# Ordering of the GpSimd instruction stream around the cross-half value copies in a four-stage attention pipeline written in raw Bass

A Trainium2 kernel in raw Bass, reviewed for correctness before it was run.

## The reference

~~~python
import numpy as np
import jax
import jax.numpy as jnp
def _softmax(x, axis=-1):
    return jax.nn.softmax(x, axis=axis)
def _gelu(x):
    return jax.nn.gelu(x, approximate=True)
def _silu(x):
    return jax.nn.silu(x)
def _sigmoid(x):
    return jax.nn.sigmoid(x)
def _layernorm(x, axis=-1, eps=1e-05):
    m = jnp.mean(x, axis=axis, keepdims=True)
    v = jnp.var(x, axis=axis, keepdims=True)
    return (x - m) / jnp.sqrt(v + eps)
def _scatter_add(tgt, idx, src, axis=0):
    return tgt.at[idx].add(src)
def _segment_sum(src, seg, n):
    return jax.ops.segment_sum(src, seg, n)
kernel_name = 'mk_rec_standalone_d1_rec_r8_585824'
def setup_inputs(seed: int=0):
    np.random.seed(seed)
    _w = jnp.asarray
    def _rec_inputs():
        import jax
        import jax.numpy as jnp
        _rk = jax.random.key(seed)
        r_x = -0.000154596 + 0.999967 * jax.random.normal(jax.random.fold_in(_rk, 1), (2048, 64, 128), jnp.float32)
        return r_x
    r_x = _rec_inputs()
    def _L0_rec_setup():
        import jax, jax.numpy as jnp
        import numpy as np
        B, F, E = (2048, 64, 128)
        ATT_D, HEADS = (32, 4)
        def _split_heads(t):
            b, f, _ = t.shape
            return t.reshape(b, f, HEADS, ATT_D).transpose(2, 0, 1, 3)
        key = jax.random.key(seed)
        k0, k1, k2, k3, k4 = jax.random.split(key, 5)
        return {'x': jax.random.normal(k0, (B, F, E), dtype=jnp.float32), 'W_query': jax.random.normal(k1, (E, ATT_D * HEADS), dtype=jnp.float32) * 0.05, 'W_key': jax.random.normal(k2, (E, ATT_D * HEADS), dtype=jnp.float32) * 0.05, 'W_value': jax.random.normal(k3, (E, ATT_D * HEADS), dtype=jnp.float32) * 0.05, 'W_res': jax.random.normal(k4, (E, ATT_D * HEADS), dtype=jnp.float32) * 0.05}
    _L0_rec_all = _L0_rec_setup()
    _L0_rec_in = {k: v for k, v in _L0_rec_all.items() if k in ('W_query', 'W_key', 'W_value', 'W_res')}
    del _L0_rec_all
    return {'r_x': r_x, 'L0_rec_W_query': _L0_rec_in['W_query'], 'L0_rec_W_key': _L0_rec_in['W_key'], 'L0_rec_W_value': _L0_rec_in['W_value'], 'L0_rec_W_res': _L0_rec_in['W_res']}
def reference(r_x, L0_rec_W_query, L0_rec_W_key, L0_rec_W_value, L0_rec_W_res):
    import jax
    import jax.numpy as jnp
    def _L0_rec_ref(x, W_query, W_key, W_value, W_res):
        import jax, jax.numpy as jnp
        import numpy as np
        B, F, E = (2048, 64, 128)
        ATT_D, HEADS = (32, 4)
        def _split_heads(t):
            b, f, _ = t.shape
            return t.reshape(b, f, HEADS, ATT_D).transpose(2, 0, 1, 3)
        q = _split_heads(jnp.einsum('bfe,ed->bfd', x, W_query))
        k = _split_heads(jnp.einsum('bfe,ed->bfd', x, W_key))
        v = _split_heads(jnp.einsum('bfe,ed->bfd', x, W_value))
        scores = jnp.einsum('hbqd,hbkd->hbqk', q, k)
        attn = jax.nn.softmax(scores, axis=-1)
        out = jnp.einsum('hbqk,hbkd->hbqd', attn, v)
        out = out.transpose(1, 2, 0, 3).reshape(x.shape[0], x.shape[1], HEADS * ATT_D)
        out = out + jnp.einsum('bfe,ed->bfd', x, W_res)
        return jax.nn.relu(out)
    y = _L0_rec_ref(r_x, L0_rec_W_query, L0_rec_W_key, L0_rec_W_value, L0_rec_W_res)
    return y
_drawn_inputs = setup_inputs
def setup_inputs(seed=0):
    import zlib
    import numpy as np
    out = dict(_drawn_inputs(seed))
    spreads = {}
    factors = {}
    for name, (base, spread) in spreads.items():
        noise = np.random.default_rng([zlib.crc32(name.encode()), seed]).standard_normal(out[name].shape)
        drawn = base * np.exp(spread * noise) if base else spread * noise
        out[name] = jnp.asarray(drawn.astype(out[name].dtype))
    for name, factor in factors.items():
        out[name] = (out[name] * factor).astype(out[name].dtype)
    return out
~~~

## The kernel before

This version failed with a data race:

~~~text
RaceCondition: Serialization hazard (Pool instruction with Q7 core 4 reading SBUF partitions 64-79 then Pool instruction with Q7 core 0 reading SBUF partitions 64-79): the earlier instruction is Pool instruction #15 and engine Pool is only synchronized with Pool instructions through #13 when the current instruction issues; two Q7 cores both reading, or both writing, the same 16 SBUF partitions at the same time can corrupt data and hang the Pool engine (seen on trn2 hardware). Make the Pool engine wait for the earlier instruction's completion before it issues the current one.
Earlier instruction:
I-1863 :  PL TensorTensor wait:S[xhi_ready]>=4 out=[dt.float32r@x_lo3_set:[[512, 128], [1, 512]]] in=[dt.float32@x_t_set+512:[[1024, 128], [1, 512]], dt.float32@x_hi3_set:[[512, 128], [1, 512]]] op=AluOpType.subtract  update:S[xlo_ready]++1
Current instruction:
I-1865 :  PL TensorCopy wait:S[vr_ready]>=2 out=[dt.float32@v_other0_set:[[264, 64], [1, 264]]] in=[dt.float32@vr0_set+67584:[[1056, 64], [528, 2], [1, 132]]]  update:S[v_moved]++1
~~~

~~~python
from contextlib import ExitStack
import concourse.bass as bass
from concourse import mybir
F32 = mybir.dt.float32
F32R = mybir.dt.float32r
ALU = mybir.AluOpType
ACT = mybir.ActivationFunctionType
AX_X = mybir.AxisListType.X
P = 128
HEADS = 4
D = 32
F = 64
BLK = 32
PAIRS = 2
SEQS = 2
TILES = 4
HALF = 2
BANK = 512
TOK = TILES * P
HTOK = HALF * P
VW = D + 1
RING = 4
def attention_program(nc, x, w_query, w_key, w_value, w_res, out):
    B, _, E = x.shape
    COLS = HEADS * D
    assert E == P and COLS == P and x.shape[1] == F and F * SEQS == P
    N = B // (SEQS * TILES)
    assert N * SEQS * TILES == B and N % RING == 0 and N > 2 * RING
    x_blocks = x.rearrange("(n u s) (g t) (b i) -> n b t (u s g) i", u=TILES, s=SEQS, t=BLK, i=BLK)
    out_bodies = out.rearrange("(n u s) f e -> n (s f) u e", u=TILES, s=SEQS)
    with ExitStack() as ctx:
        def sb(name, shape, dt=F32):
            return ctx.enter_context(nc.sbuf_tensor(name, shape, dt))
        def banks(name, n=1):
            return ctx.enter_context(nc.psum_tensor(name, [P, n * BANK], F32))
        def sem(name):
            return ctx.enter_context(nc.semaphore(name))
        ident = sb("ident", [P, P])
        w_raw = sb("w_raw", [P, 4, COLS])
        w_hi = sb("w_hi", [P, 4, COLS], F32R)
        w_lo = sb("w_lo", [P, 4, COLS], F32R)
        x_in = sb("x_in", [P, 2, TOK])
        x_t = sb("x_t", [P, 2, TOK])
        x_hi = [sb(f"x_hi{n}", [P, TOK], F32R) for n in range(RING)]
        x_lo = [sb(f"x_lo{n}", [P, TOK], F32R) for n in range(RING)]
        y = sb("y", [P, RING, TILES, COLS])
        member = sb("member", [P, 2])
        q = sb("q", [P, TOK])
        k_diag = sb("k_diag", [P, 2, TOK])
        vr = [sb(f"vr{n}", [P, 2, 4, HALF, PAIRS, VW]) for n in range(RING)]
        v_other = [sb(f"v_other{n}", [P, 2, HALF, PAIRS, VW]) for n in range(RING)]
        row_max = sb("row_max", [P, PAIRS * TILES * 2])
        shifted = sb("shifted", [P, PAIRS, TILES, 2, F])
        probs = sb("probs", [P, PAIRS, TILES, 2, F])
        probs_t = [sb(f"probs_t{n}", [P, 2, HALF * PAIRS, P]) for n in range(2)]
        inv_sum = sb("inv_sum", [P, 2, TILES * PAIRS])
        attn = sb("attn", [P, 2, TILES, HEADS, D])
        ps_s, ps_o = banks("ps_s", PAIRS), banks("ps_o", 2)
        ps_q, ps_k, ps_vr, ps_pt = banks("ps_q"), banks("ps_k"), banks("ps_vr"), banks("ps_pt")
        w_loaded = sem("w_loaded")
        x_loaded = [sem(f"x_loaded{n}") for n in range(2)]
        y_stored = [sem(f"y_stored{n}") for n in range(2)]
        ident_zero, ident_ready = sem("ident_zero"), sem("ident_ready")
        ones_ready, member_zero, member_ready = sem("ones_ready"), sem("member_zero"), sem("member_ready")
        whi_ready, wlo_ready = sem("whi_ready"), sem("wlo_ready")
        xt_done, xhi_ready, xlo_ready = sem("xt_done"), sem("xhi_ready"), sem("xlo_ready")
        k_done, q_done, q_ready = sem("k_done"), sem("q_done"), sem("q_ready")
        s_done, max_ready, shifted_ready, probs_ready = sem("s_done"), sem("max_ready"), sem("shifted_ready"), sem("probs_ready")
        o_done, inv_ready, attn_ready, y_ready = sem("o_done"), sem("inv_ready"), sem("attn_ready"), sem("y_ready")
        k_ready, v_moved = sem("k_ready"), sem("v_moved")
        vr_done, vr_ready = sem("vr_done"), sem("vr_ready")
        pt_done, pt_ready, sum_ready = sem("pt_done"), sem("pt_ready"), sem("sum_ready")
        block = ctx.enter_context(nc.Block())
        def run(step):
            for i in range(N + 4):
                step(i, i % RING)
        def run_looped(engine, step):
            for i in range(RING):
                step(i, i)
            with engine.Fori(1, N // RING - 1) as ring:
                for n in range(RING):
                    step(ring * RING + n, n)
            for i in range(N - RING, N + 3):
                step(i, i % RING)
        def has(i):
            return not isinstance(i, int) or 0 <= i < N
        def halves(i, a):
            return i * 2 + a + 1
        def dma_count(i, n, each):
            return (i - n % 2) * (8 * each) + 16 * each
        @block.sync
        def _(sp):
            def load(i, n):
                for b in range(E // BLK):
                    sp.dma_start(x_in[b * BLK:(b + 1) * BLK, n % 2].rearrange("t (c i) -> t c i", i=BLK),
                                 x_blocks[i, b]).then_inc(x_loaded[n % 2], 16)
            def step(i, n):
                if has(i + 5):
                    sp.wait_ge(xt_done, i + 4)
                    load(i + 5, n + 1)
                if has(i - 4):
                    sp.wait_ge(y_ready, i - 3)
                    sp.dma_start(out_bodies[i - 4], y[:, n]).then_inc(y_stored[n % 2], 16)
            for i in range(5):
                if i >= 2:
                    sp.wait_ge(xt_done, i - 1)
                load(i, i)
            run(step)
            for n in range(2):
                sp.wait_ge(y_stored[n], 8 * N)
        @block.gpsimd
        def _(pool):
            def round_off(i, n):
                pool.wait_ge(xhi_ready, i + 1)
                if has(i - 4):
                    pool.wait_ge(vr_done, halves(i - 4, 1))
                nc.gpsimd.tensor_tensor(x_lo[n][:, :], x_t[:, n % 2], x_hi[n][:, :].bitcast(F32),
                                        ALU.subtract).then_inc(xlo_ready, 1)
            def move_v(i, n):
                pool.wait_ge(vr_ready, halves(i, 1))
                if has(i - 4):
                    pool.wait_ge(o_done, i - 3)
                for j in range(2):
                    nc.gpsimd.tensor_copy(
                        v_other[n][j * F:(j + 1) * F].rearrange("k a t p d -> k a (t p d)"),
                        vr[n][(1 - j) * F:(2 - j) * F, :, j].rearrange("k a t p d -> k a (t p d)"),
                    ).then_inc(v_moved, 1)
                    pool.wait_ge(v_moved, i * 2 + j + 1)
            def add_residual(i, n):
                pool.wait_ge(attn_ready, i + 1)
                if has(i - 4):
                    pool.wait_ge(y_stored[n % 2], dma_count(i - 4, n, 1))
                for a in range(2):
                    nc.gpsimd.tensor_tensor(
                        y[:, n, a * HALF:(a + 1) * HALF].rearrange("k t (p j d) -> k j (t p) d", j=2, d=D),
                        attn[:, n % 2, a * HALF:(a + 1) * HALF].rearrange("k t (p j) d -> k j (t p) d", j=2),
                        vr[n][:, a, 2:4, :, :, 0:D].rearrange("k j t p d -> k j (t p) d"),
                        ALU.add).then_inc(sum_ready, 1)
            def step(i, n):
                if has(i + 2):
                    round_off(i + 2, (n + 2) % RING)
                if has(i - 1):
                    move_v(i - 1, (n + 3) % RING)
                if has(i - 3):
                    add_residual(i - 3, (n + 1) % RING)
            nc.gpsimd.memset(ident[:, :], 0.0).then_inc(ident_zero, 1)
            pool.wait_ge(ident_zero, 1)
            nc.gpsimd.affine_select(out=ident[:, :], in_=ident[:, :], compare_op=ALU.not_equal, fill=1.0, base=0,
                                    pattern=[[-1, P]], channel_multiplier=1).then_inc(ident_ready, 1)
            for n in range(RING):
                last = nc.gpsimd.memset(vr[n][:, :, :, :, :, :], 1.0)
            last.then_inc(ones_ready, 1)
            pool.wait_ge(ones_ready, 1)
            round_off(0, 0)
            round_off(1, 1)
            run(step)
        @block.tensor
        def _(pe):
            def project(ps, w, i, n, done):
                nc.tensor.matmul(ps[:, :], w_hi[:, w, :], x_hi[n][:, :], start=True, stop=False)
                nc.tensor.matmul(ps[:, :], w_lo[:, w, :], x_hi[n][:, :], start=False, stop=False)
                nc.tensor.matmul(ps[:, :], w_hi[:, w, :], x_lo[n][:, :], start=False, stop=True).then_inc(done, 1)
            def project_k(i, n):
                pe.wait_ge(xlo_ready, i + 1)
                if has(i - 1):
                    pe.wait_ge(k_ready, i * 2)
                project(ps_k, 1, i, n, k_done)
            def project_q(i, n):
                if has(i - 1):
                    pe.wait_ge(q_ready, i)
                project(ps_q, 0, i, n, q_done)
            def project_vr(i, n, a):
                if a == 1 or has(i - 1):
                    pe.wait_ge(vr_ready, halves(i, a) - 1)
                w_vr_hi = w_hi[:, 2:4, :].rearrange("p w c -> p (w c)")
                w_vr_lo = w_lo[:, 2:4, :].rearrange("p w c -> p (w c)")
                for t in range(HALF):
                    ps = ps_vr[:, t * 2 * COLS:(t + 1) * 2 * COLS]
                    tok = slice((a * HALF + t) * P, (a * HALF + t + 1) * P)
                    nc.tensor.matmul(ps, x_hi[n][:, tok], w_vr_hi, start=True, stop=False)
                    if a == 1 and t == 1:
                        await_values(i + 1)
                    nc.tensor.matmul(ps, x_hi[n][:, tok], w_vr_lo, start=False, stop=False)
                    if a == 1 and t == 1:
                        await_scores(i + 1)
                    last = nc.tensor.matmul(ps, x_lo[n][:, tok], w_vr_hi, start=False, stop=True)
                last.then_inc(vr_done, 1)
            def score(u):
                for p in range(PAIRS):
                    for s in range(SEQS):
                        rows, tok, at = slice(p * F, (p + 1) * F), slice(u * P + s * F, u * P + (s + 1) * F), p * BANK + u * P
                        last = nc.tensor.matmul(ps_s[s * F:(s + 1) * F, at:at + 2 * F], q[rows, tok], k_diag[rows, :, tok],
                                                start=True, stop=True)
                return last
            def transpose_probs(i, a):
                if a == 1 or has(i - 1):
                    pe.wait_ge(pt_ready, halves(i, a) - 1)
                for t in range(HALF):
                    for p in range(PAIRS):
                        c, pair = t * PAIRS + p, probs[:, p, a * HALF + t].rearrange("q j f -> q (j f)")
                        last = nc.tensor.transpose(ps_pt[:, c * P:(c + 1) * P], pair, ident[:, :])
                last.then_inc(pt_done, 1)
            def weigh_values(n, u, p):
                a, t = u // HALF, u % HALF
                for j in range(2):
                    for s in range(SEQS):
                        rows, at = slice(j * F, (j + 1) * F), j * BANK + (u * PAIRS + p) * VW
                        values = vr[n][rows, a, j, t, p, :] if s == j else v_other[n][rows, a, t, p, :]
                        last = nc.tensor.matmul(ps_o[s * F:(s + 1) * F, at:at + VW],
                                                probs_t[n % 2][rows, a, t * PAIRS + p, s * F:(s + 1) * F], values,
                                                start=True, stop=True)
                return last
            def await_values(i):
                if has(i - 3):
                    pe.wait_ge(v_moved, (i - 3) * 2 + 2)
                    pe.wait_ge(pt_ready, halves(i - 3, 1))
                if has(i - 4):
                    pe.wait_ge(attn_ready, i - 3)
            def await_scores(i):
                if has(i):
                    if has(i - 1):
                        pe.wait_ge(shifted_ready, i)
                    pe.wait_ge(k_ready, i * 2 + 2)
                    pe.wait_ge(q_ready, i + 1)
            def step(i, n):
                m = (n + 1) % RING
                if not has(i - 1):
                    await_values(i)
                    await_scores(i)
                for u in range(TILES):
                    if has(i):
                        last_s = score(u)
                    if has(i - 3):
                        weigh_values(m, u // 2, u % 2)
                if has(i):
                    last_s.then_inc(s_done, 1)
                if has(i - 3):
                    for u in range(TILES):
                        last_o = weigh_values(m, HALF + u // 2, u % 2)
                    last_o.then_inc(o_done, 1)
                if has(i + 1):
                    project_k(i + 1, m)
                if has(i - 1):
                    pe.wait_ge(probs_ready, i)
                    transpose_probs(i - 1, 0)
                if has(i):
                    project_vr(i, n, 0)
                if has(i + 1):
                    project_q(i + 1, m)
                if has(i - 1):
                    transpose_probs(i - 1, 1)
                if has(i):
                    project_vr(i, n, 1)
            pe.wait_ge(ident_ready, 1)
            pe.wait_ge(wlo_ready, 1)
            project_k(0, 0)
            project_q(0, 0)
            run_looped(pe, step)
        @block.scalar
        def _(act):
            def copy_k(i, j):
                if j == 0:
                    act.wait_ge(k_done, i + 1)
                    if has(i - 1):
                        act.wait_ge(s_done, i)
                nc.scalar.activation(k_diag[:, j], ps_k[:, :], ACT.Copy, scale=member[:, j:j + 1]).then_inc(k_ready, 1)
            def copy_q(i):
                act.wait_ge(q_done, i + 1)
                nc.scalar.copy(q[:, :], ps_q[:, :]).then_inc(q_ready, 1)
            def copy_vr(i, n, a):
                act.wait_ge(vr_done, halves(i, a))
                if has(i - 4):
                    act.wait_ge(o_done, i - 3)
                    act.wait_ge(sum_ready, halves(i - 4, a))
                nc.scalar.copy(
                    vr[n][:, a, :, :, :, 0:D],
                    ps_vr[:, :].rearrange("k (t j p d) -> k j t p d", t=HALF, j=4, p=PAIRS)).then_inc(vr_ready, 1)
            def copy_pt(i, n, a):
                act.wait_ge(pt_done, halves(i, a))
                if has(i - 2):
                    act.wait_ge(o_done, i - 1)
                nc.scalar.copy(probs_t[n % 2][:, a].rearrange("p c q -> p (c q)"), ps_pt[:, :]).then_inc(pt_ready, 1)
            def clip(i, n):
                act.wait_ge(sum_ready, halves(i, 1))
                nc.scalar.activation(y[:, n].rearrange("k t c -> k (t c)"), y[:, n].rearrange("k t c -> k (t c)"),
                                     ACT.Relu).then_inc(y_ready, 1)
            def step(i, n):
                if has(i - 4):
                    clip(i - 4, n)
                if has(i + 1):
                    copy_k(i + 1, 0)
                if has(i - 1):
                    copy_pt(i - 1, n + 1, 0)
                if has(i + 1):
                    copy_k(i + 1, 1)
                if has(i):
                    copy_vr(i, n, 0)
                if has(i + 1):
                    copy_q(i + 1)
                if has(i - 1):
                    copy_pt(i - 1, n + 1, 1)
                if has(i):
                    copy_vr(i, n, 1)
                    act.wait_ge(shifted_ready, i + 1)
                    if has(i - 1):
                        act.wait_ge(pt_done, halves(i - 1, 1))
                    nc.scalar.activation(probs[:, :].rearrange("q p u j f -> q (p u j f)"),
                                         shifted[:, :].rearrange("q p u j f -> q (p u j f)"),
                                         ACT.Exp).then_inc(probs_ready, 1)
            for w, weight in enumerate((w_query, w_key)):
                act.dma_start(w_raw[:, w, :], weight).then_inc(w_loaded, 16)
            for w, weight in ((2, w_value), (3, w_res)):
                for j in range(2):
                    act.dma_start(w_raw[:, w, j * F:(j + 1) * F].rearrange("e (p d) -> e p d", p=PAIRS),
                                  weight.rearrange("e (p j d) -> e j p d", p=PAIRS, j=2)[:, j]).then_inc(w_loaded, 16)
            act.wait_ge(w_loaded, 96)
            nc.scalar.copy(w_hi[:, :, :], w_raw[:, :, :]).then_inc(whi_ready, 1)
            act.wait_ge(member_ready, 1)
            copy_k(0, 0)
            copy_k(0, 1)
            copy_q(0)
            act.wait_ge(ones_ready, 1)
            run(step)
        @block.vector
        def _(dve):
            def split_x(i, n):
                dve.wait_ge(x_loaded[n % 2], dma_count(i, n, 4))
                if has(i - 2):
                    dve.wait_ge(xlo_ready, i - 1)
                nc.vector.transpose(x_t[:, n % 2], x_in[:, n % 2]).then_inc(xt_done, 1)
                dve.wait_ge(xt_done, i + 1)
                if has(i - 4):
                    dve.wait_ge(vr_done, halves(i - 4, 1))
                nc.vector.tensor_copy(x_hi[n][:, :], x_t[:, n % 2]).then_inc(xhi_ready, 1)
            def step(i, n):
                scores = ps_s[:, :].rearrange("q (g f) -> q g f", f=F)
                heads = ps_o[:, :].rearrange("q (j c) -> q j c", j=2)[:, :, 0:TILES * PAIRS * VW].rearrange(
                    "q j (u d) -> q j u d", d=VW)
                if has(i):
                    dve.wait_ge(s_done, i + 1)
                    nc.vector.reduce_max(row_max[:, :], scores, AX_X).then_inc(max_ready, 1)
                    dve.wait_ge(max_ready, i + 1)
                    if has(i - 1):
                        dve.wait_ge(probs_ready, i)
                    nc.vector.tensor_tensor(shifted[:, :].rearrange("q p u j f -> q (p u j) f"), scores,
                                            row_max[:, :].unsqueeze(2).to_broadcast([P, PAIRS * TILES * 2, F]),
                                            ALU.subtract).then_inc(shifted_ready, 1)
                if has(i - 3):
                    dve.wait_ge(o_done, i - 2)
                    nc.vector.reciprocal(inv_sum[:, :, :], heads[:, :, :, D]).then_inc(inv_ready, 1)
                    dve.wait_ge(inv_ready, i - 2)
                    if has(i - 5):
                        dve.wait_ge(sum_ready, halves(i - 5, 1))
                    nc.vector.tensor_tensor(
                        attn[:, (n + 1) % 2].rearrange("q u (p j) d -> q j (u p) d", j=2), heads[:, :, :, 0:D],
                        inv_sum[:, :, :].unsqueeze(3).to_broadcast([P, 2, TILES * PAIRS, D]),
                        ALU.mult).then_inc(attn_ready, 1)
                if has(i + 3):
                    split_x(i + 3, (n + 3) % RING)
            nc.vector.memset(member[:, :], 0.0).then_inc(member_zero, 1)
            dve.wait_ge(member_zero, 1)
            for h in range(HEADS):
                last = nc.vector.memset(member[h * D:(h + 1) * D, h % 2:h % 2 + 1], 1.0)
            last.then_inc(member_ready, 1)
            dve.wait_ge(whi_ready, 1)
            nc.vector.tensor_tensor(w_lo[:, :, :], w_raw[:, :, :], w_hi[:, :, :].bitcast(F32),
                                    ALU.subtract).then_inc(wlo_ready, 1)
            for i in range(3):
                split_x(i, i)
            run(step)
_INS = ["r_x", "L0_rec_W_query", "L0_rec_W_key", "L0_rec_W_value", "L0_rec_W_res"]
def kernel(**inputs):
    import numpy as _np
    import concourse.bacc as _bacc
    from concourse import mybir as _mybir
    from concourse.bass_utils import run_bass_kernel_spmd as _run
    nc = _bacc.Bacc("TRN2", target_bir_lowering=False, num_devices=1)
    arrays, args = {}, []
    for name in _INS:
        a = _np.ascontiguousarray(inputs[name])
        arrays[f"in_{name}_dram"] = a
        args.append(nc.dram_tensor(f"in_{name}_dram", a.shape, _mybir.dt.from_np(a.dtype), kind="ExternalInput").ap())
    shape = inputs["r_x"].shape
    out = nc.dram_tensor("out_0_dram", shape, _mybir.dt.float32, kind="ExternalOutput").ap()
    attention_program(nc, *args, out)
    r = _run(nc, [arrays], core_ids=[0])
    return r.results[0]["out_0_dram"]
~~~

## The change

The kernel runs 256 groups of eight sequences through a software pipeline across all engines. GpSimd computes the low half of the x split, copies the other head's values across partition halves, and adds the residual. The change makes `move_v` wait on `xlo_ready`, so that the preceding `round_off` on GpSimd has completed on all Q7 cores before a copy reads another core's partitions. The threshold `min(i + 4, N)` follows the number of `round_off` calls issued by that step and stops at the total.

~~~diff
--- before.py
+++ after.py
@@ -117,8 +117,9 @@
                 nc.gpsimd.tensor_tensor(x_lo[n][:, :], x_t[:, n % 2], x_hi[n][:, :].bitcast(F32),
                                         ALU.subtract).then_inc(xlo_ready, 1)
             def move_v(i, n):
                 pool.wait_ge(vr_ready, halves(i, 1))
+                pool.wait_ge(xlo_ready, min(i + 4, N))
                 if has(i - 4):
                     pool.wait_ge(o_done, i - 3)
                 for j in range(2):
                     nc.gpsimd.tensor_copy(
~~~

## The check

The check is the build for the chip, then a run in the instruction-level simulator with its race detector on. The run must end, and the outputs must be finite and agree with the reference within bounds. The ways it can end:

A. it passes
B. a data race: two accesses to the same memory (SBUF, PSUM or DRAM) that nothing orders, a PSUM bank conflict among them
C. a semaphore race: a wait that different increments can meet, or an increment or clear that is not ordered with a wait and can change what the wait sees
D. deadlock or hang: instructions wait on each other for ever, whether the build finds the cycle, the simulator stops, or the run times out
E. NaN or inf turns up in an output or on the way
F. wrong values: finite, but they differ from the reference by more than the check allows
G. a read of memory that was never written or still holds another tile's data, or an access out of bounds
H. the build refuses the kernel: no space, an operand or instruction that the hardware rules do not allow, or a check of the builder such as low-precision accumulation
I. the chip stops the program with an error

## The review, before the run

**What the new wait must do.** `move_v` copies `vr[n][(1 - j) * F:(2 - j) * F...]` into the other 64 partitions. For j=0, Q7 core 0 therefore reads partitions 64-79, which core 4 reads in every `round_off` and `add_residual`. The Trainium skill (GPSIMD Engine Reference) says consecutive Pool instructions are no barrier between cores. The detector wants every earlier such Pool instruction complete before the copy issues, by a happens-before chain and not by likely timing.

**Steady state, steps 1 to 253 (N = 2048/8 = 256).** Step s issues `round_off(s+2)`, then `move_v(s-1)`, then `add_residual(s-3)`. After `round_off(s+2)`, `xlo_ready` ends at s+3. The wait in `move_v(s-1)` is `min(s+3, 256)`, so it names exactly the Pool instruction before it. Everything earlier is covered too, because the detector reports a prefix ("through #13"). The reported case, `round_off(3)` before `move_v(0)`, now waits for 4 and is closed.

**Within and after `move_v`.** Each copy is followed by `pool.wait_ge(v_moved, i * 2 + j + 1)`, so j=0 to j=1 and j=1 to `add_residual` are ordered. `add_residual` followed by `round_off` uses the same core-to-partition mapping, so it is safe.

**Drain, step 254: least trust.** `has(i + 2)` is false at 254, so no `round_off` runs. The Pool order is then:
- step 253: `round_off(255)`, `move_v(252)`, `add_residual(250)` (two adds on 128 partitions);
- step 254: `move_v(253)`.

The new wait is `min(257, 256) = 256`. It was already met by `round_off(255)`, before `add_residual(250)` was issued, and says nothing about those adds. The other waits need checking for a transitive path:
- `vr_ready >= 508` comes from `copy_vr(253, 1)`. That waits for `sum_ready` only at `halves(249, 1)`. Earlier on ACT, `clip(249)` waits for the same value.
- Behind it, PE has waited for `v_moved >= 504`, `xlo_ready >= 255` and `attn_ready >= 251`. `attn(250)` on DVE waits for `sum_ready` of group 248 only.
- `o_done >= 250` comes from PE and carries nothing newer.
- Pool's own last `v_moved` wait ends at `move_v(252)`.

The first waiters on `sum_ready` of group 250 are `clip(250)` and `copy_vr(254, ·)`, both in ACT step 254 and after the increment to 508. So nothing orders `add_residual(250)` before `move_v(253)`. In the adds, core 4 reads partitions 64-79 of `attn` and `vr`; in the copy, core 0 reads 64-79 of `vr`. This is the same serialization hazard with another earlier instruction. Steps 255 and 256 have the same order.

**Deadlock.** The new wait names increments of instructions already issued on Pool, so it cannot form a cycle. PE's `await_values(i + 1)` needs `move_v(i-2)`, `attn(i-3)` and, through `pt_ready`, the second `copy_pt` of group i-2, all reachable.

**Semaphores.** `x_loaded` has one load in flight per parity. `y_stored` has two semaphores for four slots. Stores i-4 and i-2 share one, and nothing makes the second wait for the first, while `add_residual(i)` waits for the count through i-4. That is a smaller suspicion, which depends on how the detector treats same-queue DMA increments.

**Buffers.** These are found safe:
- `vr` reuse: `o_done` and `sum_ready` in `copy_vr`.
- `v_other` reuse: `o_done`.
- `x_lo` reuse: `vr_done`.
- `attn` reuse: `sum_ready` of i-5.
- `probs` reuse: `pt_done`.
- `q` and `k_diag` reuse: `s_done`.
- The `vr` ones column is set before ACT starts its copies (`ones_ready`).

**PSUM.** `ps_s` and `ps_o` are rewritten only after `shifted_ready` and `attn_ready`. The two `ps_vr` groups in one bank run one after the other.

**Numerics.** The three-term hi/lo product and max-shifted softmax are sound.

Chances: A 9%, B 77%, C 7%, D 2%, E 1%, F 2%, G 1%, H 1%, I 0%.

Forecast: B

## The result

The version failed with a semaphore race.

~~~text
SemaphoreRace: Pool (I-1941) waits for semaphore $103 y_stored0 >= 16, which can be met by SP (I-101) (incremented it to 16) and also by SP (I-115) (incremented it to 32): on hardware the wait may pass after either.
~~~

## The repair

A later version passed the same check. Against the failing version:

~~~diff
--- before.py
+++ after.py
@@ -59,7 +59,7 @@
         ps_q, ps_k, ps_vr, ps_pt = banks("ps_q"), banks("ps_k"), banks("ps_vr"), banks("ps_pt")
         w_loaded = sem("w_loaded")
         x_loaded = [sem(f"x_loaded{n}") for n in range(2)]
-        y_stored = [sem(f"y_stored{n}") for n in range(2)]
+        y_stored = [sem(f"y_stored{n}") for n in range(RING)]
         ident_zero, ident_ready = sem("ident_zero"), sem("ident_ready")
         ones_ready, member_zero, member_ready = sem("ones_ready"), sem("member_zero"), sem("member_ready")
         whi_ready, wlo_ready = sem("whi_ready"), sem("wlo_ready")
@@ -86,8 +86,8 @@
             return not isinstance(i, int) or 0 <= i < N
         def halves(i, a):
             return i * 2 + a + 1
-        def dma_count(i, n, each):
-            return (i - n % 2) * (8 * each) + 16 * each
+        def dma_count(i, n):
+            return (i - n % 2) * 32 + 64
         @block.sync
         def _(sp):
             def load(i, n):
@@ -100,14 +100,14 @@
                     load(i + 5, n + 1)
                 if has(i - 4):
                     sp.wait_ge(y_ready, i - 3)
-                    sp.dma_start(out_bodies[i - 4], y[:, n]).then_inc(y_stored[n % 2], 16)
+                    sp.dma_start(out_bodies[i - 4], y[:, n]).then_inc(y_stored[n], 16)
             for i in range(5):
                 if i >= 2:
                     sp.wait_ge(xt_done, i - 1)
                 load(i, i)
             run(step)
-            for n in range(2):
-                sp.wait_ge(y_stored[n], 8 * N)
+            for n in range(RING):
+                sp.wait_ge(y_stored[n], 16 * N // RING)
         @block.gpsimd
         def _(pool):
             def round_off(i, n):
@@ -119,6 +119,8 @@
             def move_v(i, n):
                 pool.wait_ge(vr_ready, halves(i, 1))
                 pool.wait_ge(xlo_ready, min(i + 4, N))
+                if has(i - 3):
+                    pool.wait_ge(sum_ready, halves(i - 3, 1))
                 if has(i - 4):
                     pool.wait_ge(o_done, i - 3)
                 for j in range(2):
@@ -130,7 +132,7 @@
             def add_residual(i, n):
                 pool.wait_ge(attn_ready, i + 1)
                 if has(i - 4):
-                    pool.wait_ge(y_stored[n % 2], dma_count(i - 4, n, 1))
+                    pool.wait_ge(y_stored[n], (i - n) // RING * 16)
                 for a in range(2):
                     nc.gpsimd.tensor_tensor(
                         y[:, n, a * HALF:(a + 1) * HALF].rearrange("k t (p j d) -> k j (t p) d", j=2, d=D),
@@ -325,7 +327,7 @@
         @block.vector
         def _(dve):
             def split_x(i, n):
-                dve.wait_ge(x_loaded[n % 2], dma_count(i, n, 4))
+                dve.wait_ge(x_loaded[n % 2], dma_count(i, n))
                 if has(i - 2):
                     dve.wait_ge(xlo_ready, i - 1)
                 nc.vector.transpose(x_t[:, n % 2], x_in[:, n % 2]).then_inc(xt_done, 1)
~~~

## Which parts matter

Each of these was run through the same check:

- only the part of the repair at lines 103 to 103 (from `sp.dma_start(out_bodies[i - 4], y[:, n]).then_inc(y_stored[n % 2], 16)`) of the failing version: was refused by the build ("IndexError: list index out of range /   line 91, in attention_program: @block.sync /   line 108, in _: run(step)")
- only the part of the repair at lines 109 to 110 (from `for n in range(2):`) of the failing version: was refused by the build ("IndexError: list index out of range /   line 386, in kernel: attention_program(nc, *args, out) /   line 91, in attention_program: @block.sync")
- only the part of the repair at lines 133 to 328 (from `pool.wait_ge(y_stored[n % 2], dma_count(i - 4, n, 1))`) of the failing version: was refused by the build ("IndexError: list index out of range /   line 157, in _: run(step) /   line 76, in run: step(i, i % RING)")
- the repair without its part at lines 62 to 62 (from `y_stored = [sem(f"y_stored{n}") for n in range(2)]`) of the failing version: was refused by the build ("IndexError: list index out of range /   line 91, in attention_program: @block.sync /   line 108, in _: run(step)")
- the repair without its part at lines 109 to 110 (from `for n in range(2):`) of the failing version: deadlocked ("DeadlockException: Deadlock detected! / simulate(): machine quiescent with 5 timeline(s) still parked — deadlock: /   core 0 I-17289: parked on SemWait { wait: SyncWait { sync_type: semaphore, id: 97, ant_name: Some("barrier_Pool_Activation_PE_DVE_SP_release"), wait_mode: sem_ge_imm, wait_value: Some(1), wait_reg: None }, receive_overhead_ns: 4 }")
- the repair without its part at lines 122 to 122 (from `if has(i - 4):`) of the failing version: failed with a data race ("RaceCondition: Serialization hazard (Pool instruction with Q7 core 4 reading SBUF partitions 64-79 then Pool instruction with Q7 core 0 reading SBUF partitions 64-79): the earlier instruction is Pool instruction #1275 and engine Pool is only synchronized with Pool instructions through #1273 when the current instruction issues; two Q7 cores both reading, or both writing, the same 16 SBUF partitions at the same time can corrupt data and hang the Pool engine (seen on trn2 hardware). Make the Pool engine wait for the earlier instruction's completion before i")

## Why

**The fault.** Four `y` slots share two store semaphores. SP stores group g with `sp.dma_start(out_bodies[i - 4], y[:, n]).then_inc(y_stored[n % 2], 16)`, so groups 0 and 2 both increment `y_stored0`: 0 to 16, then 16 to 32. Pool guards reuse of slot 0 with `pool.wait_ge(y_stored[n % 2], dma_count(i - 4, n, 1))`. With `(i - n % 2) * (8 * each) + 16 * each`, group 4 gives 0 * 8 + 16 = 16. No other group on `y_stored0` gives 16, so the reported wait belongs to `add_residual(4)`, in Pool step 7.

**Order of events.** SP issues store(0) in its step 4 and store(2) in its step 6. One SP step is a wait, four loads, a wait and a store. Two steps make 14 instructions, which fits I-101 and I-115.

Store(2) waits for `y_ready` >= 3. That needs `clip(2)`, and so `add_residual(2)` in Pool step 5, which precedes Pool's wait in step 7. Store(2) may therefore be in flight before that wait passes. Nothing makes store(2) wait for store(0) to complete, so increments of either can bring the count to 16. Store(4) cannot, because it needs `add_residual(4)` itself.

**Why it appears now.** The change did not touch these lines. The version before stopped at `move_v(0)`, in Pool step 1. The added `xlo_ready` wait removed that race, and the run reached step 7.

**What cures it.** The cure is one semaphore per slot:
- `range(RING)` semaphores, with the increment on `y_stored[n]`;
- the threshold `(i - n) // RING * 16`;
- the final wait `16 * N // RING`, which is 1024 for 64 stores per slot.

Store(i) now follows `clip(i)`, which follows `add_residual(i)`, which has waited for store(i-4). One semaphore never has two stores in flight. This is real ordering and does not merely silence the check.

The repair without the `sum_ready` wait failed with a data race and no semaphore race. That wait is therefore not needed for the reported fault.

The semaphore lines must go together. A two-entry list indexed by `n` gave IndexError. Keeping the old final wait of 8 * 256 = 2048 deadlocked, since each semaphore ends at 1024.

**A second fault.** `pool.wait_ge(sum_ready, halves(i - 3, 1))` removes a separate Pool race at the drain. Counting Pool instructions from the first message (`round_off(3)` is the tenth in the code and is reported as #15), the second add of `add_residual(250)` is 1270 + 5 = #1275. The last copy of `move_v(252)` is #1273. These are the numbers in the message of the run without that wait, so the race is between `add_residual(250)` and `move_v(253)`.

**Unrelated lines.** The `dma_count` edit leaves the `x_loaded` counts as they were: `* 32 + 64` equals the old form with `each` = 4.

**Not settled.** Whether the wait would in practice pass early is not shown. The new semaphore list alone, with the rest unchanged, was not run.

## On a chip

Yes, it could do harm: the Trainium skill's page on DMA states that two DMAs in flight on one semaphore can bring a wait to its count before the earlier has fully landed, and reports this on trn2. By the code, `add_residual(4)` could then overwrite `y` slot 0 while store(0) still reads it, which would spoil group 0's output. How likely that is with this kernel's timing is not shown.

## The review in hindsight

The review described the cause and then chose another letter. It wrote that "Stores i-4 and i-2 share one, and nothing makes the second wait for the first, while `add_residual(i)` waits for the count through i-4", and then called this "a smaller suspicion, which depends on how the detector treats same-queue DMA increments".

That reservation was left open. The skill's DMA page does not speak of the detector, but it settles the hardware side: completion is not in order within an issuing engine, and two DMAs in flight on one semaphore can fill each other's count. Working out `add_residual(4)` would have given a threshold of 16 with stores 0 and 2 both able to reach it.

The forecast rested on the drain, where "nothing orders `add_residual(250)` before `move_v(253)`". That finding was right: the run of the repair without the `sum_ready` wait failed there. What the review left out was which fault is met first. Pool reaches the shared wait in step 7 and the drain copy in step 254, and the check reports the first failure.

## What to carry to other kernels

When DMA completions guard a ring of slots, count the DMAs that may be in flight on each semaphore. If two can be, a wait for the first alone can be met by the second, so use one semaphore per slot, check that a slot's next DMA cannot issue before its last one has completed, and change the list, increments, thresholds and final wait together. When a kernel has several faults, place each in run order: a fix for an early one lets the run reach the next. Recheck a wait that orders "the previous instruction" in the drain steps, where that producer has stopped being issued.
